# Ordering of the GpSimd condition-weight block builds, the table-dependent weight loads and the second-layer constant wait in the two-layer routed FFN kernel

A Trainium2 kernel in raw Bass, reviewed for correctness before it was run.

## The reference

~~~python
import numpy as np
import jax
import jax.numpy as jnp
def _softmax(x, axis=-1):
    return jax.nn.softmax(x, axis=axis)
def _gelu(x):
    return jax.nn.gelu(x, approximate=True)
def _silu(x):
    return jax.nn.silu(x)
def _sigmoid(x):
    return jax.nn.sigmoid(x)
def _layernorm(x, axis=-1, eps=1e-05):
    m = jnp.mean(x, axis=axis, keepdims=True)
    v = jnp.var(x, axis=axis, keepdims=True)
    return (x - m) / jnp.sqrt(v + eps)
def _scatter_add(tgt, idx, src, axis=0):
    return tgt.at[idx].add(src)
def _segment_sum(src, seg, n):
    return jax.ops.segment_sum(src, seg, n)
kernel_name = 'mk_adaln_ffn_d2_seqx_r4_892973'
def setup_inputs(seed: int=0):
    np.random.seed(seed)
    _w = jnp.asarray
    def _rec_inputs():
        import jax
        import jax.numpy as jnp
        _rk = jax.random.key(seed)
        x = -7.109e-05 + 0.9999 * jax.random.normal(jax.random.fold_in(_rk, 1), (64, 64, 1024), jnp.float32)
        _lenS = 64 - jax.random.randint(jax.random.fold_in(_rk, 7), (64,), 0, max(1, 64 // 4) + 1, jnp.int32)
        _lenS2 = 64 - jax.random.randint(jax.random.fold_in(_rk, 8), (64,), 0, max(1, 64 // 4) + 1, jnp.int32)
        itok_B_0_15 = jax.random.randint(jax.random.fold_in(_rk, 11), (64,), 0, 16, jnp.int32)
        itok_B_1_14 = jax.random.randint(jax.random.fold_in(_rk, 12), (64,), 1, 15, jnp.int32)
        return (x, itok_B_0_15, itok_B_1_14)
    x, itok_B_0_15, itok_B_1_14 = _rec_inputs()
    def _L0_cond_setup():
        import jax, jax.numpy as jnp
        import numpy as np
        B, C, T = (64, 64, 1024)
        S, D = (16, 64)
        key = jax.random.key(seed)
        k1, k2, k3 = jax.random.split(key, 3)
        x = jax.random.normal(k1, (B, C, T), dtype=jnp.float32)
        condition = jax.random.randint(k2, (B,), 0, S, dtype=jnp.int64)
        bound = float(np.sqrt(6.0 / C))
        weights = jax.random.uniform(k3, (S, C, D), dtype=jnp.float32, minval=-bound, maxval=bound)
        return {'x': x, 'condition': condition, 'weights': weights}
    _L0_cond_all = _L0_cond_setup()
    _L0_cond_in = {k: v for k, v in _L0_cond_all.items() if k in ('weights',)}
    del _L0_cond_all
    def _L0_ffn_setup():
        import jax, jax.numpy as jnp
        import numpy as np
        B_, S, D = (4, 1024, 1024)
        E, R, O = (8, 16, 1024)
        TOP_K = 2
        SCALING = 8.0 / R
        key = jax.random.key(seed)
        ks = jax.random.split(key, 5)
        x = jax.random.normal(ks[0], (B_, S, D), dtype=jnp.float32)
        router_w = jax.random.normal(ks[1], (E, D), dtype=jnp.float32) * (1.0 / np.sqrt(D))
        router_b = jax.random.normal(ks[2], (E,), dtype=jnp.float32) * 0.01
        A = jax.random.normal(ks[3], (E, R, D), dtype=jnp.float32) * (1.0 / np.sqrt(D))
        Bm = jax.random.normal(ks[4], (E, O, R), dtype=jnp.float32) * 0.02
        return {'x': x, 'router_w': router_w, 'router_b': router_b, 'A': A, 'Bm': Bm}
    _L0_ffn_all = _L0_ffn_setup()
    _L0_ffn_in = {k: v for k, v in _L0_ffn_all.items() if k in ('router_w', 'router_b', 'A', 'Bm')}
    del _L0_ffn_all
    def _L1_cond_setup():
        import jax, jax.numpy as jnp
        import numpy as np
        B, S, D_IN = (8, 512, 1024)
        A, D_OUT = (16, 1024)
        key = jax.random.key(seed)
        k1, k2, k3 = jax.random.split(key, 3)
        x = jax.random.normal(k1, (B, S, D_IN), dtype=jnp.float32)
        weight = jax.random.normal(k2, (A, D_OUT, D_IN), dtype=jnp.float32) * 0.02
        adapter_ids = jax.random.randint(k3, (B,), 0, A, dtype=jnp.int64)
        return {'x': x, 'weight': weight, 'adapter_ids': adapter_ids}
    _L1_cond_all = _L1_cond_setup()
    _L1_cond_in = {k: v for k, v in _L1_cond_all.items() if k in ('weight',)}
    del _L1_cond_all
    def _L1_ffn_setup():
        import jax, jax.numpy as jnp
        import numpy as np
        TOP_K = 2
        SCALING = 32.0 / 64.0
        key = jax.random.key(seed)
        ks = jax.random.split(key, 6)
        Bsz, S, Din, Dout, R, E = (4, 512, 1024, 1024, 64, 16)
        x = jax.random.normal(ks[0], (Bsz, S, Din), dtype=jnp.float32)
        base_w = jax.random.normal(ks[1], (Dout, Din), dtype=jnp.float32) * 0.02
        base_b = jax.random.normal(ks[2], (Dout,), dtype=jnp.float32) * 0.02
        A = jax.random.normal(ks[3], (R, Din), dtype=jnp.float32) * (1.0 / np.sqrt(Din))
        B = jax.random.normal(ks[4], (E, Dout, R), dtype=jnp.float32) * 0.02
        router_w = jax.random.normal(ks[5], (E, Din), dtype=jnp.float32) * 0.02
        return {'x': x, 'base_w': base_w, 'base_b': base_b, 'A': A, 'B': B, 'router_w': router_w}
    _L1_ffn_all = _L1_ffn_setup()
    _L1_ffn_in = {k: v for k, v in _L1_ffn_all.items() if k in ('base_w', 'base_b', 'A', 'B', 'router_w')}
    del _L1_ffn_all
    return {'x': x, 'itok_B_0_15': itok_B_0_15, 'itok_B_1_14': itok_B_1_14, 'L0_cond_weights': _L0_cond_in['weights'], 'L0_ffn_router_w': _L0_ffn_in['router_w'], 'L0_ffn_router_b': _L0_ffn_in['router_b'], 'L0_ffn_A': _L0_ffn_in['A'], 'L0_ffn_Bm': _L0_ffn_in['Bm'], 'L1_cond_weight': _L1_cond_in['weight'], 'L1_ffn_base_w': _L1_ffn_in['base_w'], 'L1_ffn_base_b': _L1_ffn_in['base_b'], 'L1_ffn_A': _L1_ffn_in['A'], 'L1_ffn_B': _L1_ffn_in['B'], 'L1_ffn_router_w': _L1_ffn_in['router_w']}
def reference(x, itok_B_0_15, itok_B_1_14, L0_cond_weights, L0_ffn_router_w, L0_ffn_router_b, L0_ffn_A, L0_ffn_Bm, L1_cond_weight, L1_ffn_base_w, L1_ffn_base_b, L1_ffn_A, L1_ffn_B, L1_ffn_router_w):
    import jax
    import jax.numpy as jnp
    def _L0_cond_ref(x, condition, weights):
        import jax, jax.numpy as jnp
        import numpy as np
        B, C, T = (64, 64, 1024)
        S, D = (16, 64)
        W = weights[condition]
        return jnp.einsum('bct,bcd->bdt', x, W)
    def _L0_ffn_ref(x, router_w, router_b, A, Bm):
        import jax, jax.numpy as jnp
        import numpy as np
        B_, S, D = (4, 1024, 1024)
        E, R, O = (8, 16, 1024)
        TOP_K = 2
        SCALING = 8.0 / R
        flat = x.reshape(-1, x.shape[-1])
        N = flat.shape[0]
        logits = flat @ router_w.T + router_b
        probs = jax.nn.softmax(logits, axis=-1)
        topv, topi = jax.lax.top_k(probs, TOP_K)
        gates = topv / jnp.sum(topv, axis=-1, keepdims=True)
        w = jnp.zeros((N, E), dtype=flat.dtype).at[jnp.arange(N)[:, None], topi].add(gates)
        h = jnp.einsum('nd,erd->ner', flat, A)
        hw = h * w[:, :, None]
        out = jnp.einsum('ner,eor->no', hw, Bm) * SCALING
        return out.reshape(*x.shape[:-1], O)
    def _L1_cond_ref(x, weight, adapter_ids):
        import jax, jax.numpy as jnp
        import numpy as np
        B, S, D_IN = (8, 512, 1024)
        A, D_OUT = (16, 1024)
        w = weight[adapter_ids]
        return jnp.einsum('bij,bkj->bik', x, w)
    def _L1_ffn_ref(x, base_w, base_b, A, B, router_w):
        import jax, jax.numpy as jnp
        import numpy as np
        TOP_K = 2
        SCALING = 32.0 / 64.0
        base_out = jnp.einsum('bsi,oi->bso', x, base_w) + base_b
        res_hidden = jnp.einsum('bsi,ri->bsr', x, A)
        logits = jnp.einsum('bsi,ei->bse', x, router_w)
        probs = jax.nn.softmax(logits, axis=-1)
        topw, topi = jax.lax.top_k(probs, TOP_K)
        topw = topw / (jnp.sum(topw, axis=-1, keepdims=True) + 1e-06)
        num_experts = B.shape[0]
        combine = jnp.sum(jax.nn.one_hot(topi, num_experts, dtype=x.dtype) * topw[..., None], axis=-2)
        delta = jnp.einsum('bse,bsr,eor->bso', combine, res_hidden, B)
        return base_out + delta * SCALING
    x = x + _L0_ffn_ref(_L0_cond_ref(x, itok_B_0_15, L0_cond_weights), L0_ffn_router_w, L0_ffn_router_b, L0_ffn_A, L0_ffn_Bm)
    x = x + _L1_ffn_ref(_L1_cond_ref(x, L1_cond_weight, itok_B_1_14), L1_ffn_base_w, L1_ffn_base_b, L1_ffn_A, L1_ffn_B, L1_ffn_router_w)
    return x
_drawn_inputs = setup_inputs
def setup_inputs(seed=0):
    import zlib
    import numpy as np
    out = dict(_drawn_inputs(seed))
    spreads = {}
    factors = {'L0_ffn_router_b': 64.0, 'L1_ffn_base_b': 3.013}
    for name, (base, spread) in spreads.items():
        noise = np.random.default_rng([zlib.crc32(name.encode()), seed]).standard_normal(out[name].shape)
        drawn = base * np.exp(spread * noise) if base else spread * noise
        out[name] = jnp.asarray(drawn.astype(out[name].dtype))
    for name, factor in factors.items():
        out[name] = (out[name] * factor).astype(out[name].dtype)
    return out
~~~

## The kernel before

This version deadlocked:

~~~text
DeadlockException: Deadlock detected!
simulate(): machine quiescent with 18 timeline(s) still parked — deadlock:
  core 0 I-1485: parked on SemWait { wait: SyncWait { sync_type: semaphore, id: 130, ant_name: Some("yz_done"), wait_mode: sem_ge_imm, wait_value: Some(3), wait_reg: None }, receive_overhead_ns: 7 }
  core 0 I-1487: parked on DeviceAcquire { device: Engine { engine: DVE, component: WAIT_STAGE }, role: OTHER, parts: DeviceParts { mask: 65535, mode: 0 } }
  core 0 I-1489: parked on DeviceAcquire { device: Engine { engine: DVE, component: WAIT_STAGE }, role: OTHER, parts: DeviceParts { mask: 65535, mode: 0 } }
  core 0 I-1491: parked on DeviceAcquire { device: Engine { engine: DVE, component: WAIT_STAGE }, role: OTHER, parts: DeviceParts { mask: 65535, mode: 0 } }
  core 0 I-1493: parked on DeviceAcquire { device: Engine { engine: DVE, component: WAIT_STAGE }, role: OTHER, parts: DeviceParts { mask: 65535, mode: 0 } }
  core 0 I-1495: parked on DeviceAcquire { device: Engine { engine: DVE, component: WAIT_STAGE }, role: OTHER, parts: DeviceParts { mask: 65535, mode: 0 } }
  core 0 I-1497: parked on DeviceAcquire { device: Engine { engine: DVE, component: WAIT_STAGE }, role: OTHER, parts: DeviceParts { mask: 65535, mode: 0 } }
  core 0 I-1499: parked on DeviceAcquire { device: Engine { engine: DVE, component: WAIT_STAGE }, role: OTHER, parts: DeviceParts { mask: 65535, mode: 0 } }
[cut]
~~~

Parts that the change does not touch are left out, as marked.

~~~python
from contextlib import ExitStack
import concourse.bass as bass
from concourse import mybir
F32 = mybir.dt.float32
F32R = mybir.dt.float32r
I32 = mybir.dt.int32
ALU = mybir.AluOpType
ACT = mybir.ActivationFunctionType
AX = mybir.AxisListType
P = 128
NB, C, D = 64, 64, 1024
KC = D // P
NW = 16
E0, R0 = 8, 16
E1, R1 = 16, 64
Z0 = E0 + E0 * R0
Z1 = R1 + E1
GB = 4
GR = GB * C
GT = GR // P
NG = NB // GB
RING = 4
PAIRS_MAX = (NB + NW) // 2
SLOTS = 2 * PAIRS_MAX + 16
DUMMY = NB
BIG = 3.0e38
T_LOAD, T_STORE, T_ADAPTER = 0, SLOTS, 2 * SLOTS
T_START = T_ADAPTER + NW + 1
T_USED = T_START + NW + 2
T_LAST = T_USED + 1
T_END = T_LAST + NW + 1
# ... lines 32 to 42 left out
def build(nc, xT, id0, id1, w0, p0T, rb0, b0T, w1T, baseT, q1T, bias1, out):
    x1s = nc.dram_tensor("x1_scratch", (NB, P, KC * C), F32, kind="Internal").ap()
    y1s = nc.dram_tensor("y1_scratch", (DUMMY + SLOTS, C, D), F32, kind="Internal").ap()
    ctx = ExitStack()
    with ctx:
        def sem(name):
            return ctx.enter_context(nc.semaphore(name))
        def sb(stack, name, shape, dt=F32):
            return stack.enter_context(nc.sbuf_tensor(name, shape, dt))
# ... lines 52 to 65 left out
        sv = sb(consts, "sv", [P, 8, GT])
        with ExitStack() as s:
            xg = [sb(s, f"xg{i}", [P, KC, GR]) for i in range(RING)]
            x1g = [sb(s, "x1g0", [P, GB, KC, C])]
            p0 = sb(s, "p0", [P, KC, Z0])
# ... lines 71 to 78 left out
        base_lo = sb(ctx, "base_lo", [P, KC, D], F32R)
        with ExitStack() as s:
            raw = sb(s, "raw", [P, KC, D])
            b0_hi = sb(s, "b0_hi", [P, D], F32R)
            b0_lo = sb(s, "b0_lo", [P, D], F32R)
            h0_hi = sb(s, "h0_hi", [P, GR], F32R)
            h0_lo = sb(s, "h0_lo", [P, GR], F32R)
            with ExitStack() as s0:
                x1g.append(sb(s0, "x1g1", [P, GB, KC, C]))
            xp = sb(s, "xp", [P, 2, 2, KC, C])
            xp_hi = sb(s, "xp_hi", [P, KC, P], F32R)
            xp_lo = sb(s, "xp_lo", [P, KC, P], F32R)
            yp = sb(s, "yp", [P, D])
        with ExitStack() as s:
            yn = sb(s, "yn", [P, GT, D])
            xr = sb(s, "xr", [P, GB, KC, C])
# ... lines 95 to 104 left out
        psum = ctx.enter_context(nc.psum_tensor("psum", [P, 8 * 512], F32))
# ... lines 106 to 111 left out
        raw_in = [sem(f"raw_in{i}") for i in range(KC)]
        xg_in = [sem(f"xg_in{i}") for i in range(RING)]
        x1_out = [sem(f"x1_out{i}") for i in range(2)]
        iota_done = sem("iota_done")
# ... lines 116 to 123 left out
        const_split_hi = sem("const_split_hi")
        const_split = sem("const_split")
        blk_zero = sem("blk_zero")
        blk_ready = sem("blk_ready")
        z_done = sem("z_done")
        z_copied = sem("z_copied")
        yz_done = sem("yz_done")
        shift0 = sem("shift0")
        exp0 = sem("exp0")
# ... lines 133 to 141 left out
        base_lo_done = sem("base_lo_done")
        xp_in = sem("xp_in")
        xp_hi_done = sem("xp_hi_done")
        xp_lo_done = sem("xp_lo_done")
        mm_done = sem("mm_done")
        yp_act = sem("yp_act")
# ... lines 148 to 161 left out
        ct_done = sem("ct_done")
        combT_ready = sem("combT_ready")
        bc_done = sem("bc_done")
        hwt_ready = sem("hwt_ready")
        hw_hi_done = sem("hw_hi_done")
        hw_lo_done = sem("hw_lo_done")
        acc_done = sem("acc_done")
        out_added = sem("out_added")
        out_stored = sem("out_stored")
        iota_f = idx[:, 0:96]
        part_f = idx[:, 96:97]
        id_f = idx[0:NB, 97:98]
        q_f = idx[0:NB, 98:99]
        even_f = idx[0:NB, 99:100]
        first_f = idx[0:NB, 100:101]
        slot_f = idx[0:NB, 101:102]
        pos_b = idx[0:NB, 102:103]
        np_f = idx[0:NW, 103:104]
        used_f = idx[0:NW, 104:105]
        rank_f = idx[0:NW, 105:106]
        pos_f = idx[0:NW, 106:107]
        part16_f = idx[0:NW, 107:108]
        count_f = idx[0:NW, 108:109]
        ones_f = idx[0:NB, 128:192]
        hot_f = idx[0:NB, 192:208]
        hot_even_f = idx[0:NB, 208:224]
        tmp_f = idx[0:NB, 224:288]
        before_f = idx[0:NB, 288:352]
        m_f = idx[0:NB, 352:352 + SLOTS]
        r_f = idx[0:NW, 448:448 + NW + 1]
        g_f = idx[0:NW, 480:480 + NW + 2]
        rows_f = idx[0:1, 512:512 + T_END]
        slot_iota = idx[0:1, 760:760 + SLOTS]
        cmp_f = idx[0:NW, 760:776]
        eq_f = idx[0:NW, 776:792]
        iota_i = idx[:, 860:956].bitcast(I32)
        part_i = idx[:, 956:957].bitcast(I32)
        id_i = idx[0:NB, 957:958].bitcast(I32)
        id_row_i = idx[0:NW, 960:1024].bitcast(I32)
        hotT_f = idx[0:NW, 1024:1088]
        npw_f = idx[0:NW, 1088:1152]
        prefix_ps = bank(7)[0:NB, 0:16]
        npb_ps = bank(7)[0:NB, 16:32]
        npc_ps = bank(7)[0:NW, 32:33]
        pos_ps = bank(7)[0:NB, 33:34]
        start_ps = bank(7)[0:NB, 34:34 + NW + 2]
        rows_ps = bank(7)[0:1, 64:64 + T_LAST]
        fill_ps = bank(7)[0:1, 320:320 + SLOTS]
        block = ctx.enter_context(nc.Block())
        def w_used(e):
            return e.value_load(table[0:1, T_USED:T_USED + 1], min_val=1, max_val=NW)
        def start_of(e, u):
            return e.value_load(table[0:1, bass.ds(T_START + u, 1)], min_val=0, max_val=PAIRS_MAX)
        def xp_of(j, ks):
            return xp[:, bass.ds(j % 2, 1), :, ks, :].rearrange("p a b i c -> p (a b) i c")
        def last_of(e, u):
            return e.value_load(table[0:1, bass.ds(T_LAST + u, 1)], min_val=0, max_val=PAIRS_MAX - 1)
        @block.sync
        def _(sp):
            def load_x(g, slot):
                sp.dma_start(xg[slot][:, :, :], xT[bass.ds(g, 1), :, :, :].rearrange("g p i r -> p (g i) r")
                             ).then_inc(xg_in[slot], 16)
            sp.dma_start(p0[:, :, :], p0T).then_inc(p0_in, 16)
            for g in range(RING):
                load_x(g, g)
            def store_x(g, slot):
                sp.wait_ge(x1_added, 4 * g + 4)
                sp.dma_start(x1s[bass.ds(g * GB, GB), :, :].rearrange("b p (i c) -> p b i c", c=C),
                             x1g[slot % 2][:, :, :, :]).then_inc(x1_out[slot % 2], 16)
            with sp.Fori(0, NG // RING - 1) as t:
                g0 = t * RING
                for s in range(RING):
                    store_x(g0 + s, s)
                    load_x(g0 + s + RING, s)
            for s in range(RING):
                store_x(NG - RING + s, s)
            for s in range(2):
                sp.wait_ge(x1_out[s], 16 + 16 * (NG // 2))
            sp.wait_ge(table_ready, 1)
            def load_pair(j):
                for h in range(2):
                    b = sp.value_load(table[0:1, bass.ds(T_LOAD + 2 * j + h, 1)], min_val=0, max_val=NB - 1)
                    sp.dma_start(xp[:, bass.ds(j % 2, 1), h, :, :].rearrange("p a i c -> p (a i) c"),
                                   x1s[bass.ds(b, 1), :, :].rearrange("b p (i c) -> p (b i) c", c=C)
                                   ).then_inc(xp_in, 16)
            load_pair(0)
            sp.wait_ge(xp_in, 32)
            load_pair(1)
            used = w_used(sp)
            total = start_of(sp, used)
            with sp.Fori(0, total) as j:
                split, landed = sp.snap(2 * j + 2), sp.snap(32 * j + 64)
                sp.wait_ge(xp_lo_done, split)
                sp.wait_ge(xp_in, landed)
                load_pair(j + 2)
                sp.wait_ge(yp_act, j + 1)
                sp.wait_ge(yp_dve, j + 1)
                for h in range(2):
                    b = sp.value_load(table[0:1, bass.ds(T_STORE + 2 * j + h, 1)],
                                        min_val=0, max_val=DUMMY + SLOTS - 1)
                    sp.dma_start(y1s[bass.ds(b, 1), :, :].rearrange("b c k -> (b c) k"),
                                   yp[h * C:(h + 1) * C, :]).then_inc(yp_out, 16)
            sp.wait_ge(yp_out, total * 32 + 32)
            sp.wait_ge(w_lo_done, used * KC + KC)
            sp.wait_ge(xp_lo_done, total * 2 + 2)
            sp.wait_ge(xp_in, total * 32 + 64)
            def load_group(g):
                sp.dma_start(yn[:, :, :], y1s[bass.ds(g * GB, GB), :, :].rearrange("(m b) c k -> (b c) m k", m=GT)
                             ).then_inc(yn_in, 16)
            def load_xr(g):
                sp.dma_start(xr[:, :, :, :], x1s[bass.ds(g * GB, GB), :, :].rearrange("b p (i c) -> p b i c", c=C)
                             ).then_inc(xr_in, 16)
            def store_out(g):
                sp.wait_ge(out_added, (g + 1) * KC)
                sp.dma_start(out[bass.ds(g * GB, GB), :, :].rearrange("b p (i c) -> p b i c", c=C),
                             xr[:, :, :, :]).then_inc(out_stored, 16)
                sp.wait_ge(out_stored, (g + 1) * 16)
            load_group(0)
            load_xr(0)
            with sp.Fori(0, NG - 1) as g:
                sp.wait_ge(yT_done, (g + 1) * 4)
                load_group(g + 1)
                store_out(g)
                load_xr(g + 1)
            store_out(NG - 1)
        @block.gpsimd
        def _(pool):
            pool.iota(iota_i, pattern=[[1, 96]], base=0, channel_multiplier=0).then_inc(iota_done, 1)
            pool.iota(part_i, pattern=[[0, 1]], base=0, channel_multiplier=1).then_inc(iota_done, 1)
            pool.memset(yp[0:1, 0:1], 0.0).then_inc(yp_out, 32)
            for s in range(2):
                pool.memset(x1g[s][0:1, 0, 0, 0:1], 0.0).then_inc(x1_out[s], 16)
            pool.memset(ident[:, :], 0.0).then_inc(ident_done, 1)
            pool.wait_ge(ident_done, 1)
            pool.affine_select(out=ident[:, :], in_=ident[:, :], compare_op=ALU.not_equal, fill=1.0,
                               base=0, pattern=[[-1, P]], channel_multiplier=1).then_inc(ident_done, 1)
            for s in range(2):
                pool.memset(w0blk[s][:, :, :], 0.0).then_inc(blk_zero, 1)
            pool.wait_ge(blk_zero, 2)
            pool.wait_ge(const_in, 16 * 9)
            def w0_block(g, slot):
                for m in range(GT):
                    for h in range(2):
                        a = pool.value_load(ids0[0:1, bass.ds(g * GB + m * 2 + h, 1)], min_val=0, max_val=NW - 1)
                        last = pool.tensor_copy(w0blk[slot][h * C:(h + 1) * C, m, h * C:(h + 1) * C],
                                                w0tab[h * C:(h + 1) * C, bass.ds(a * C, C)])
                        last.then_inc(blk_ready, 1)
            for g in range(2):
                w0_block(g, g)
            pool.wait_ge(table_ready, 1)
            a0 = pool.value_load(table[0:1, T_ADAPTER:T_ADAPTER + 1], min_val=0, max_val=NW)
            for i in range(KC):
                pool.dma_start(raw[:, i, :], w1T[bass.ds(a0, 1), i, :, :].rearrange("a p k -> p (a k)")
                             ).then_inc(raw_in[i], 16)
            with pool.Fori(1, NG // 2) as t:
                g0 = t * 2
                for s in range(2):
                    pool.wait_ge(yz_done, g0 + s - 1)
                    w0_block(g0 + s, s)
            for i in range(KC):
                pool.wait_ge(w_hi_done, i + 1)
                pool.tensor_tensor(w_lo[:, i, :], raw[:, i, :], w_hi[:, i, :].bitcast(F32), ALU.subtract
                                   ).then_inc(w_lo_done, 1)
                pool.wait_ge(w_lo_done, i + 1)
                pool.dma_start(raw[:, i, :], baseT[i, :, :]).then_inc(raw_in[i], 16)
            used = w_used(pool)
            with pool.Fori(1, used + 1) as u:
                a = pool.value_load(table[0:1, bass.ds(T_ADAPTER + u, 1)], min_val=0, max_val=NW)
                for i in range(KC):
                    pool.wait_ge(base_lo_done, i + 1)
                    pool.wait_ge(w_lo_done, u * KC - KC + i + 1)
                    pool.dma_start(raw[:, i, :], w1T[bass.ds(a, 1), i, :, :].rearrange("a p k -> p (a k)")
                                 ).then_inc(raw_in[i], 16)
        @block.scalar
        def _(act):
            act.dma_start(id_i, id1.rearrange("(b a) -> b a", a=1)).then_inc(const_in, 16)
            act.dma_start(id_row_i, id1.partition_broadcast(NW)).then_inc(const_in, 16)
            act.dma_start(ids0[0:1, :], id0.rearrange("(a b) -> a b", a=1)).then_inc(const_in, 16)
            for h in range(2):
                act.dma_start(w0tab[h * C:(h + 1) * C, :], w0).then_inc(const_in, 16)
            act.dma_start(rbias[:, :], rb0.partition_broadcast(P)).then_inc(const_in, 16)
            act.dma_start(b0raw[:, :], b0T).then_inc(const_in, 16)
            act.dma_start(q1raw[:, :, :], q1T).then_inc(const_in, 16)
            act.dma_start(bias[:, :], bias1).then_inc(const_in, 16)
            def w_high(i, n_in):
                act.wait_ge(raw_in[i], n_in)
                act.activation(w_hi[:, i, :], raw[:, i, :], ACT.Copy).then_inc(w_hi_done, 1)
            def z_copy(g):
                act.wait_ge(z_done, g + 1)
                act.activation(zsb[:, :, :], z_ps, ACT.Copy).then_inc(z_copied, 1)
            def group0(g, last=False):
                act.wait_ge(shift0, g + 1)
                act.activation(sm[:, 1, :, 0:E0], sm[:, 0, :, 0:E0], ACT.Exp).then_inc(exp0, 1)
                if not last:
                    z_copy(g + 1)
                act.wait_ge(h0T_done, g + 1)
                act.activation(h0_hi[:, :], h0T_ps, ACT.Copy).then_inc(h0_hi_done, 1)
            z_copy(0)
            act.wait_ge(const_in, 16 * 9)
            act.activation(b0_hi[:, :], b0raw[:, :], ACT.Copy).then_inc(const_split_hi, 1)
            act.activation(q_hi[:, :, :], q1raw[:, :, :], ACT.Copy).then_inc(const_split_hi, 1)
            with act.Fori(0, NG - RING) as g:
                group0(g)
            for s in range(RING):
                for i in (2 * s, 2 * s + 1):
                    w_high(i, 16)
                group0(NG - RING + s, last=s == RING - 1)
            def x_high(j, half):
                ks = slice(half * KC // 2, (half + 1) * KC // 2)
                act.wait_ge(xp_in, 32 * j + 32)
                act.activation(xp_hi[:, ks, :].rearrange("p i (b c) -> p b i c", b=2), xp_of(j, ks),
                               ACT.Copy).then_inc(xp_hi_done, 1)
            def step(j, u_next=None):
                for i in range(KC):
                    act.wait_ge(mm_done, KC * j + i + 1)
                    if u_next is not None:
                        act.wait_ge(raw_in[i], 16 * u_next + 32)
                        act.activation(w_hi[:, i, :], raw[:, i, :], ACT.Copy).then_inc(w_hi_done, 1)
                    if i == KC // 2 - 1:
                        x_high(j + 1, 0)
                x_high(j + 1, 1)
                act.wait_ge(yp_out, 32 * j + 32)
                act.activation(yp[:, 0:512], psum[:, bass.ds(((j % 2) * 2 + 3) * 512, 512)],
                               ACT.Copy).then_inc(yp_act, 1)
            x_high(0, 0)
            x_high(0, 1)
            for s in range(2):
                act.wait_ge(x1_out[s], 16 + 16 * (NG // 2))
            for i in range(KC):
                act.wait_ge(raw_in[i], 32)
                act.activation(base_hi[:, i, :], raw[:, i, :], ACT.Copy).then_inc(base_hi_done, 1)
            act.wait_ge(table_ready, 1)
            used = w_used(act)
            with act.Fori(0, used) as u:
                first = start_of(act, u)
                last = last_of(act, u)
                with act.If(last > first):
                    with act.Fori(first, last) as j:
                        step(j)
                with act.Else():
                    act.nop()
                step(last, u + 1)
            def y_high(g):
                for q in range(4):
                    act.wait_ge(yT_done, 4 * g + q + 1)
                    act.activation(y_hi[:, 2 * q:2 * q + 2, :], bank(4 + q % 2).rearrange("p (i r) -> p i r", i=2),
                                   ACT.Copy).then_inc(y_hi_done, 1)
            def rh_copy(g):
                act.wait_ge(rh_done, g + 1)
                act.activation(lgT[:, :], bank(6)[R1:Z1, 0:GR], ACT.Copy).then_inc(rh_copied, 1)
# ... lines 412 to 424 left out
            rh_copy(0)
            with act.Fori(0, NG - 1) as g:
                group1(g)
                act.wait_ge(base_done, g + 1)
                y_high(g + 1)
                rh_copy(g + 1)
            group1(NG - 1)
        @block.vector
        def _(dve):
# ... lines 434 to 493 left out
            def second_layer_constants():
# ... lines 495 to 499 left out
                link(dve.tensor_copy(sel[:, :, :].rearrange("q j (h r) -> q (j h) r", r=R1),
                                     bcast(tmp_f[0:2 * E1, 0:E1], 2, R1)))
                tt(q_lo[:, :, :], q1raw[:, :, :], q_hi[:, :, :].bitcast(F32), ALU.subtract).then_inc(const_split, 1)
            def gates(link, n, desc, shift_sem, exp_sem, turn, eps):
                T = sm[:, :, :, 0:n]
# ... lines 505 to 529 left out
            def gates0(g):
                ln = Chain(dve, gate_chain, g * CH0)
                dve.wait_ge(yz_done, g + 1)
                ln(tt(sm[:, 2, :, 0:E0], yz_ps[:, :, 0:E0], bcast(rbias[:, :], 1, GT), ALU.add))
                w = gates(ln, E0, desc0, shift0, exp0, g + 1, None)
# ... lines 535 to 557 left out
            dve.wait_ge(const_split_hi, 1)
            tt(b0_lo[:, :], b0raw[:, :], b0_hi[:, :].bitcast(F32), ALU.subtract).then_inc(const_split, 1)
            gates0(0)
            hidden_low(0)
# ... lines 562 to 565 left out
            second_layer_constants()
            with dve.Fori(1, NG // RING - 1) as t:
                for s in range(RING):
                    step0(t * RING + s, s)
            for s in range(RING - 1):
                step0(NG - RING + s, s)
            add_x(NG - 1, RING - 1)
            def w_low(n, i):
                dve.wait_ge(w_hi_done, n * KC + i + 1)
                tt(w_lo[:, i, :], raw[:, i, :], w_hi[:, i, :].bitcast(F32), ALU.subtract).then_inc(w_lo_done, 1)
            def x_low(j, half):
                ks = slice(half * KC // 2, (half + 1) * KC // 2)
                dve.wait_ge(xp_hi_done, 2 * j + half + 1)
                tt(xp_lo[:, ks, :].rearrange("p i (b c) -> p b i c", b=2), xp_of(j, ks),
                   xp_hi[:, ks, :].bitcast(F32).rearrange("p i (b c) -> p b i c", b=2), ALU.subtract
                   ).then_inc(xp_lo_done, 1)
            def step(j, u_next=None):
                for i in range(KC):
# ... lines 584 to 599 left out
            used = w_used(dve)
            with dve.Fori(0, used) as u:
                first = start_of(dve, u)
                last = last_of(dve, u)
                with dve.If(last > first):
                    with dve.Fori(first, last) as j:
                        step(j)
                with dve.Else():
                    dve.nop()
                step(last, u + 1)
# ... lines 610 to 614 left out
            CH1 = 19
            chain_b = NG * CH0
            def group1(g):
                ln = Chain(dve, gate_chain, chain_b + g * CH1)
# ... lines 619 to 638 left out
            def sums(g, q):
                for o in (2 * q, 2 * q + 1):
                    dve.wait_ge(acc_done, 4 * g + q + 1)
                    X = xr[:, :, o, :]
                    dve.scalar_tensor_tensor(out=X, in0=psum[:, o * GR:(o + 1) * GR].rearrange("p (b c) -> p b c", b=GB),
                                             scalar=bias[:, o:o + 1], in1=X, op0=ALU.add, op1=ALU.add
                                             ).then_inc(out_added, 1)
            y_low(0)
            with dve.Fori(0, NG - 1) as g:
                group1(g)
                dve.wait_ge(xr_in, 16 * g + 16)
                for q in range(4):
                    dve.wait_ge(y_hi_done, 4 * g + 4 + q + 1)
                    tt(y_lo[:, 2 * q:2 * q + 2, :], bank(4 + q % 2).rearrange("p (i r) -> p i r", i=2),
                       y_hi[:, 2 * q:2 * q + 2, :].bitcast(F32), ALU.subtract).then_inc(y_lo_done, 1)
                    sums(g, q)
            group1(NG - 1)
            dve.wait_ge(xr_in, 16 * NG)
            for q in range(4):
                sums(NG - 1, q)
        @block.tensor
        def _(pe):
            mm = pe.matmul
            def index_sums(n):
                pe.wait_ge(idx_dve, n)
                if n == 1:
                    last = mm(prefix_ps, before_f, hot_f, start=True, stop=True)
                elif n == 2:
                    mm(npb_ps, ones_f, hot_even_f, start=True, stop=True)
                    last = mm(npc_ps, hot_f, even_f, start=True, stop=True)
                elif n == 3:
                    mm(pos_ps, hotT_f, pos_f, start=True, stop=True)
                    last = mm(start_ps, npw_f, g_f, start=True, stop=True)
                else:
                    mm(rows_ps[:, T_LOAD:T_STORE], part_f[0:NB, :], m_f, start=True, stop=True)
                    mm(rows_ps[:, T_STORE:T_ADAPTER], part_f[0:NB, :], m_f, start=True, stop=True)
                    mm(rows_ps[:, T_ADAPTER:T_START], part16_f, r_f, start=True, stop=True)
                    mm(rows_ps[:, T_START:T_USED], np_f, g_f, start=True, stop=True)
                    mm(rows_ps[:, T_USED:T_LAST], used_f, ones_f[0:NW, 0:1], start=True, stop=True)
                    last = mm(fill_ps, ones_f[:, 0:1], m_f, start=True, stop=True)
                last.then_inc(idx_pe, 1)
            def split_product(out, a_hi, a_lo, b_hi, b_lo, start, stop):
                mm(out, a_hi, b_hi, start=start, stop=False, skip_group_check=True)
                mm(out, a_hi, b_lo, start=False, stop=False, skip_group_check=True)
                return mm(out, a_lo, b_hi, start=False, stop=stop, skip_group_check=True)
            def z_of(g, slot):
                pe.wait_ge(xg_in[slot], (g + RING - slot) * (16 // RING))
                if not (isinstance(g, int) and g == 0):
                    pe.wait_ge(z_copied, g)
                for m in range(GT):
                    for i in range(KC):
                        last = mm(z_ps[:, m, :], xg[slot][:, i, m * P:(m + 1) * P], p0[:, i, :],
                                  start=i == 0, stop=i == KC - 1)
                last.then_inc(z_done, 1)
            def y_of(g, slot):
                pe.wait_ge(z_copied, g + 1)
                pe.wait_ge(blk_ready, 4 * g + 4)
                if not (isinstance(g, int) and g == 0):
                    pe.wait_ge(hw0_ready, 2 * g)
                for m in range(GT):
                    last = mm(yz_ps[:, m, :], w0blk[slot % 2][:, m, :], zsb[:, m, :], start=True, stop=True)
                last.then_inc(yz_done, 1)
            def group0(g, slot, last_group=False):
                if not last_group:
                    z_of(g + 1, (slot + 1) % RING)
                pe.wait_ge(hw0_ready, 2 * g + 2)
                if not (isinstance(g, int) and g == 0):
                    pe.wait_ge(h0_lo_done, g)
                for m in range(GT):
                    last = pe.transpose(h0T_ps[:, m * P:(m + 1) * P], hw0[:, m, :], ident[:, :])
                last.then_inc(h0T_done, 1)
                if not last_group:
                    y_of(g + 1, slot + 1)
                pe.wait_ge(h0_lo_done, g + 1)
                for q in range(4):
                    if not (isinstance(g, int) and g == 0):
                        pe.wait_ge(x1_added, 4 * g + q - 3)
                    for i in (2 * q, 2 * q + 1):
                        o = bank(3 + q)[:, (i % 2) * GR:(i % 2 + 1) * GR]
                        last = split_product(o, b0_hi[:, i * P:(i + 1) * P], b0_lo[:, i * P:(i + 1) * P],
                                             h0_hi[:, :], h0_lo[:, :], i % 2 == 0, i % 2 == 1)
                    last.then_inc(o_done, 1)
            pe.wait_ge(p0_in, 16)
            z_of(0, 0)
            y_of(0, 0)
            pe.wait_ge(ident_done, 2)
            for s in range(RING):
                if s == 0:
                    pe.wait_ge(const_split, 1)
                group0(s, s)
                index_sums(s + 1)
            pe.wait_ge(const_split, 2)
            with pe.Fori(1, NG // RING - 1) as t:
                g0 = t * RING
                for s in range(RING):
                    group0(g0 + s, s)
            for s in range(RING):
                group0(NG - RING + s, s, last_group=s == RING - 1)
            pe.wait_ge(x1_added, 4 * NG)
            pe.wait_ge(table_ready, 1)
            used = w_used(pe)
            with pe.Fori(0, used) as u:
                first = start_of(pe, u)
                end = start_of(pe, u + 1)
                with pe.Fori(first, end) as j:
                    for i in range(KC):
                        if i % (KC // 2) == 0:
                            pe.wait_ge(xp_lo_done, 2 * j + i // (KC // 2) + 1)
                        pe.wait_ge(w_lo_done, u * KC + i + 1)
                        for h in range(2):
                            hs = slice(h * 512, (h + 1) * 512)
                            last = split_product(psum[:, bass.ds(((j % 2) * 2 + 3 + h) * 512, 512)],
                                                 xp_hi[:, i, :], xp_lo[:, i, :],
                                                 w_hi[:, i, hs], w_lo[:, i, hs], i == 0, i == KC - 1)
                        last.then_inc(mm_done, 1)
            def transposes(g, q):
                if q == 0:
                    pe.wait_ge(yn_in, 16 * g + 16)
                if not (isinstance(g, int) and g == 0 and q < 2):
                    pe.wait_ge(y_lo_done, 4 * g + q - 1)
                for i in range(2):
                    for m in range(GT):
                        last = pe.transpose(bank(4 + q % 2)[:, (i * GT + m) * P:(i * GT + m + 1) * P],
                                            yn[:, m, (2 * q + i) * P:(2 * q + i + 1) * P], ident[:, :])
                last.then_inc(yT_done, 1)
            def rh_of(g):
                pe.wait_ge(y_lo_done, 4 * g + 4)
                for i in range(KC):
                    last = split_product(bank(6)[0:Z1, 0:GR], q_hi[:, i, :], q_lo[:, i, :],
                                         y_hi[:, i, :], y_lo[:, i, :], i == 0, i == KC - 1)
                last.then_inc(rh_done, 1)
            def acc(o):
                return psum[:, o * GR:(o + 1) * GR]
            def spread_gates(g, j):
                if j == 0:
                    pe.wait_ge(combT_ready, g + 1)
                if j >= 2:
                    pe.wait_ge(hwt_ready, KC * g + j - 1)
                mm(bank(4 + j % 2)[:, 0:GR], sel[:, j, :], combT[:, :], start=True, stop=True).then_inc(bc_done, 1)
            def group1(g, last_group=False):
                for o in range(KC):
                    if o % 2 == 0 and not (isinstance(g, int) and g == 0):
                        pe.wait_ge(out_added, KC * g - KC + o + 2)
                    for k in range(KC):
                        ws = slice(o * P, (o + 1) * P)
                        if o == 0 and k == KC - 1:
                            pe.wait_ge(rh_copied, 3 * g + 3)
                        last = split_product(acc(o), base_hi[:, k, ws], base_lo[:, k, ws],
                                             y_hi[:, k, :], y_lo[:, k, :], k == 0 and o % 2 == 0, False)
                        if o >= KC // 2 and k % (KC // 2) == 0:
                            spread_gates(g, 2 * (o - KC // 2) + k // (KC // 2))
                    if o == 0:
                        for m in range(GT):
                            t = pe.transpose(bank(7)[:, m * E1:(m + 1) * E1], lgT[:, m * P:(m + 1) * P],
                                             ident[0:E1, 0:E1])
                        t.then_inc(lt_done, 1)
                    if o == 3:
                        pe.wait_ge(comb_ready, 2 * g + 2)
                        for m in range(GT):
                            t = pe.transpose(bank(7)[0:2 * E1, m * P:(m + 1) * P], comb[:, m, :], ident[:, :])
                        t.then_inc(ct_done, 1)
                last.then_inc(base_done, 1)
                for o in range(KC):
                    for k in range(KC):
                        ws = slice(o * P, (o + 1) * P)
                        if o == 0:
                            pe.wait_ge(hw_lo_done, KC * g + k + 1)
                        last = split_product(acc(o), w_hi[:, k, ws], w_lo[:, k, ws],
                                             hw_hi[:, k, :], hw_lo[:, k, :], False, k == KC - 1)
                    if o % 2 == 1:
                        last.then_inc(acc_done, 1)
                    elif not last_group:
                        transposes(g + 1, o // 2)
                if not last_group:
                    rh_of(g + 1)
            total = start_of(pe, used)
            pe.wait_ge(yp_act, total)
            pe.wait_ge(yp_dve, total)
            pe.wait_ge(base_lo_done, KC)
            for q in range(4):
                transposes(0, q)
            rh_of(0)
            pe.wait_ge(w_lo_done, used * KC + KC)
            group1(0)
            with pe.Fori(1, NG - 1) as g:
                group1(g)
            group1(NG - 1, last_group=True)
def kernel(**inputs):
    import numpy as np
    import concourse.bacc as bacc
    from concourse.bass_utils import run_bass_kernel_spmd
    a = {k: np.asarray(v) for k, v in inputs.items()}
    chunked = lambda m: m.reshape(KC, P, -1).transpose(1, 0, 2)
    experts_b = a["L1_ffn_B"].transpose(0, 2, 1).reshape(1, E1 * R1, D)
    adapters = a["L1_cond_weight"].transpose(0, 2, 1)
    arrays = {
        "xT": a["x"].reshape(NG, GR, KC, P).transpose(0, 3, 2, 1),
        "id0": a["itok_B_0_15"],
        "id1": a["itok_B_1_14"],
        "w0": a["L0_cond_weights"].transpose(1, 0, 2).reshape(C, NW * C),
        "p0T": chunked(np.concatenate([a["L0_ffn_router_w"], a["L0_ffn_A"].reshape(E0 * R0, D)]).T),
        "rb0": a["L0_ffn_router_b"],
        "b0T": a["L0_ffn_Bm"].transpose(0, 2, 1).reshape(E0 * R0, D),
        "w1T": np.concatenate([adapters, experts_b]).reshape(NW + 1, KC, P, D),
        "baseT": a["L1_ffn_base_w"].T.reshape(KC, P, D),
        "q1T": chunked(np.concatenate([a["L1_ffn_A"], a["L1_ffn_router_w"]]).T),
        "bias1": a["L1_ffn_base_b"].reshape(KC, P).T,
    }
    nc = bacc.Bacc("TRN2", target_bir_lowering=False, num_devices=1)
    feeds, args = {}, []
    for name, array in arrays.items():
        array = np.ascontiguousarray(array)
        feeds[name] = array
        args.append(nc.dram_tensor(name, array.shape, mybir.dt.from_np(array.dtype), kind="ExternalInput").ap())
    out = nc.dram_tensor("out", (NB, P, KC * C), F32, kind="ExternalOutput").ap()
    build(nc, *args, out)
    got = run_bass_kernel_spmd(nc, [feeds], core_ids=[0]).results[0]["out"]
    return got.reshape(NB, P, KC, C).transpose(0, 3, 2, 1).reshape(NB, C, D)
~~~

## The change

The change lets the first four groups run while the adapter pairing table is still being built. GpSimd now builds the block-diagonal condition weights for groups 2 to 5 before it waits for the table, and builds the rest in its loop. TensorE waits for the second-layer split constants only where it first uses them, ahead of the layer-1 `rh_of`. The SyncE pair-load loop states its wait values directly instead of snapping them into registers, and GpSimd waits for its own last block copy before it splits weights.

~~~diff
--- before.py
+++ after.py
@@ -249,11 +249,10 @@
             load_pair(1)
             used = w_used(sp)
             total = start_of(sp, used)
             with sp.Fori(0, total) as j:
-                split, landed = sp.snap(2 * j + 2), sp.snap(32 * j + 64)
-                sp.wait_ge(xp_lo_done, split)
-                sp.wait_ge(xp_in, landed)
+                sp.wait_ge(xp_lo_done, 2 * j + 2)
+                sp.wait_ge(xp_in, (j + 2) * 32)
                 load_pair(j + 2)
                 sp.wait_ge(yp_act, j + 1)
                 sp.wait_ge(yp_dve, j + 1)
                 for h in range(2):
@@ -263,9 +262,9 @@
                                    yp[h * C:(h + 1) * C, :]).then_inc(yp_out, 16)
             sp.wait_ge(yp_out, total * 32 + 32)
             sp.wait_ge(w_lo_done, used * KC + KC)
             sp.wait_ge(xp_lo_done, total * 2 + 2)
-            sp.wait_ge(xp_in, total * 32 + 64)
+            sp.wait_ge(xp_in, (total + 2) * 32)
             def load_group(g):
                 sp.dma_start(yn[:, :, :], y1s[bass.ds(g * GB, GB), :, :].rearrange("(m b) c k -> (b c) m k", m=GT)
                              ).then_inc(yn_in, 16)
             def load_xr(g):
@@ -305,20 +304,24 @@
                         a = pool.value_load(ids0[0:1, bass.ds(g * GB + m * 2 + h, 1)], min_val=0, max_val=NW - 1)
                         last = pool.tensor_copy(w0blk[slot][h * C:(h + 1) * C, m, h * C:(h + 1) * C],
                                                 w0tab[h * C:(h + 1) * C, bass.ds(a * C, C)])
                         last.then_inc(blk_ready, 1)
+            def w0_blocks(t):
+                for s in range(2):
+                    pool.wait_ge(yz_done, 2 * t + s - 1)
+                    w0_block(2 * t + s, s)
             for g in range(2):
                 w0_block(g, g)
+            for t in range(1, RING // 2 + 1):
+                w0_blocks(t)
             pool.wait_ge(table_ready, 1)
             a0 = pool.value_load(table[0:1, T_ADAPTER:T_ADAPTER + 1], min_val=0, max_val=NW)
             for i in range(KC):
                 pool.dma_start(raw[:, i, :], w1T[bass.ds(a0, 1), i, :, :].rearrange("a p k -> p (a k)")
                              ).then_inc(raw_in[i], 16)
-            with pool.Fori(1, NG // 2) as t:
-                g0 = t * 2
-                for s in range(2):
-                    pool.wait_ge(yz_done, g0 + s - 1)
-                    w0_block(g0 + s, s)
+            with pool.Fori(RING // 2 + 1, NG // 2) as t:
+                w0_blocks(t)
+            pool.wait_ge(blk_ready, 4 * NG)
             for i in range(KC):
                 pool.wait_ge(w_hi_done, i + 1)
                 pool.tensor_tensor(w_lo[:, i, :], raw[:, i, :], w_hi[:, i, :].bitcast(F32), ALU.subtract
                                    ).then_inc(w_lo_done, 1)
@@ -726,9 +729,8 @@
                 if s == 0:
                     pe.wait_ge(const_split, 1)
                 group0(s, s)
                 index_sums(s + 1)
-            pe.wait_ge(const_split, 2)
             with pe.Fori(1, NG // RING - 1) as t:
                 g0 = t * RING
                 for s in range(RING):
                     group0(g0 + s, s)
@@ -814,8 +816,9 @@
             total = start_of(pe, used)
             pe.wait_ge(yp_act, total)
             pe.wait_ge(yp_dve, total)
             pe.wait_ge(base_lo_done, KC)
+            pe.wait_ge(const_split, 2)
             for q in range(4):
                 transposes(0, q)
             rh_of(0)
             pe.wait_ge(w_lo_done, used * KC + KC)
~~~

## The check

The check is the build for the chip, then a run in the instruction-level simulator with its race detector on. The run must end, and the outputs must be finite and agree with the reference within bounds. The ways it can end:

A. it passes
B. a data race: two accesses to the same memory (SBUF, PSUM or DRAM) that nothing orders, a PSUM bank conflict among them
C. a semaphore race: a wait that different increments can meet, or an increment or clear that is not ordered with a wait and can change what the wait sees
D. deadlock or hang: instructions wait on each other for ever, whether the build finds the cycle, the simulator stops, or the run times out
E. NaN or inf turns up in an output or on the way
F. wrong values: finite, but they differ from the reference by more than the check allows
G. a read of memory that was never written or still holds another tile's data, or an access out of bounds
H. the build refuses the kernel: no space, an operand or instruction that the hardware rules do not allow, or a check of the builder such as low-precision accumulation
I. the chip stops the program with an error

## The review, before the run

**Startup cycle (highest risk).** The parked instruction waits for `yz_done` 3, the third `y_of`.
- In the old order GpSimd built blocks 0 and 1, then waited on `table_ready`. `y_of(2)` needs `blk_ready` 12, but only 8 existed. The table needs `index_sums(4)`, which follows `group0(3)`.
- Now `w0_blocks(1)` and `w0_blocks(2)` build groups 2 to 5 first, waiting for `yz_done` 1, 2, 3 and 4. `y_of(0)` to `y_of(3)` supply these, the last inside `group0(2)`.
- `group0(3)` runs `y_of(4)`, which needs `blk_ready` 20. Six blocks give 24, which also covers `y_of(5)` in `group0(4)`. Nothing up to `index_sums(4)` now depends on `table_ready`.

**Second possible cycle.** VectorE's first steps sit in omitted lines before `second_layer_constants()`. The later loop bounds imply that `step0(3)` already handles the gates and hidden split of group 4. That needs the `h0T_done` increment of `group0(4)`. TensorE used to wait for `const_split` 2 before that group, although VectorE produces it afterwards. The wait now precedes the first `rh_of(0)`, so this edge is gone.

**Effect of the moved wait.** `q_hi`, `q_lo` and `sel` are first used in `rh_of` and `spread_gates`, both after the new wait. `group0` writes banks 3 to 6 plus the z, yz and h0T areas. Bank 7 holds the index results and is not rewritten before TensorE has passed `table_ready`. No PSUM conflict is visible.

**Block counts and reuse.**
- `w0_block` increments four times. Static groups 0–5 plus `Fori(3, 8)` for groups 6–15 give 64, equal to `4 * NG`. The new self-wait can be met and is never exceeded.
- Block g waits for `yz_done` g−1, so `y_of(g-2)` has finished with that slot. TensorE waits for 4g+4.

**Layer-0 rings.**
- `xg` slots reload after `x1_added`, which follows both the matmul and the add.
- `zsb` is overwritten only after a later `z_of`, issued behind the `y_of` that reads it.
- Output banks wait for `x1_added` 4g+q−3.

**SyncE loop.** `(j + 2) * 32` equals the old `32 * j + 64`. Only one pair is in flight when a later one is issued, so two pairs cannot mix on `xp_in`. Slot j%2 is reloaded after both halves of `x_low(j)`. Final values are total+2 pairs on `xp_in` and 2·total+2 on `xp_lo_done`, as awaited. The same expression form is used in `z_of`, so lowering should hold.

**Weight ring.** `raw` reaches 16, 32, then 48 and up. Each reload follows its consumers through `w_hi_done`, `w_lo_done` or `base_lo_done`. `w_lo_done` has two writers, GpSimd then VectorE. `raw_in` 48 is issued after all eight GpSimd increments, so they cannot mix.

**Layer-1 banks.** Reuse at j+2 is ordered through `xp_lo_done`, behind both evacuations. `yp_out` starts at 32 and adds 32 per pair, matching `32 * j + 32`.

**Bounds and values.** The loads reach index 2·41+1 = 83 of 96. Each split product keeps the three leading terms. The arithmetic is unchanged.

**Least trust.** The omitted VectorE index, table and gate chain deserves the least. Almost everything after group 2 was never reached by the previous run, and the SBUF overlay of `base_lo`, `raw` and the layer-0 buffers is partly hidden. `x1_out`, `yz_done` and `raw_in` waits appear to cover the overlay, but a race there is the main alternative, then another cycle.

A 0.62, B 0.11, C 0.06, D 0.09, E 0.01, F 0.05, G 0.02, H 0.03, I 0.01.

Forecast: A.

## The result

The version passed the check.

## Why

**The old startup cycle.** In the earlier code GpSimd builds blocks 0 and 1, then waits with `pool.wait_ge(table_ready, 1)`, and only afterwards enters the loop that builds block 2. TensorE runs `group0(0)`, `index_sums(1)` and then `group0(1)`. Inside `group0(1)`, `y_of(2)` waits with `pe.wait_ge(blk_ready, 4 * g + 4)` for 12, and `index_sums(4)` comes only after `group0(3)`.

TensorE therefore waits for GpSimd's third block. GpSimd waits for a table whose last sums TensorE has not issued. Two blocks give `blk_ready` 8, and `yz_done` stays at 2. The printed park on `yz_done` 3 agrees: `gates0(2)` waits for `g + 1`, and the next seven timelines shown queue for the DVE wait stage.

**Why the new order gets through.** `for t in range(1, RING // 2 + 1)` builds groups 2 to 5 before the table wait. Their waits, `2 * t + s - 1`, are 1, 2, 3 and 4, supplied by `y_of(0)` to `y_of(3)`. The last block that TensorE needs before `index_sums(4)` is for `y_of(4)` in `group0(3)`, which asks for 20. Six blocks give 24.

- With `range(1, RING // 2)` only 16 would exist, and the same cycle would close at `group0(3)` (not run).
- If the later loop began at `RING // 2`, groups 4 and 5 would be built twice. The count would reach 32 and let `y_of(6)` and `y_of(7)` use the wrong blocks (not run).

**Slot reuse.** Block g goes to slot g % 2 after `yz_done` g − 1, so `y_of(g - 2)` has finished reading that slot. One less in that wait would leave the overwrite unordered (not run). The sixteen groups give 64 increments, exactly what `pool.wait_ge(blk_ready, 4 * NG)` asks for.

**The wait for `const_split` 2.** VectorE gives the second increment in `second_layer_constants()`, which follows lines left out. Counting back from the later loops, those lines should hold `step0(0)` to `step0(3)`, and `step0(3)` should need the fifth `h0T_done`, from `group0(4)`. The old TensorE wait stood before `group0(4)`, so it would have formed a second cycle.

The new place, after `pe.wait_ge(base_lo_done, KC)`, is still ahead of `rh_of(0)`, the first reader of `q_lo`. Placed after `rh_of(0)`, no wait on the `q_lo` write itself would stand before that read. It would rest on waits such as `y_lo_done`, whose increments come from instructions later in VectorE's queue (not run).

**SyncE waits.** `(j + 2) * 32` is the same number as `32 * j + 64`. When `load_pair(j + 2)` is issued, all pairs up to j + 1 have landed, so increments of different pairs cannot mix. `xp_lo_done` at `2 * j + 2` means both halves of slot j % 2 have been read. The run shows that the direct expressions build and work.

**What is not settled.** All the edits ran together. The block counts, the place of `index_sums(4)` after `group0(3)` and the printed park together show that some such GpSimd reorder was necessary, although the lines that raise `table_ready` are left out. That the `const_split` move was necessary is inferred across lines left out. Whether the new `blk_ready` wait on GpSimd was needed for a hazard, and what the removed `snap` calls did, is not shown. The SBUF placement is only partly printed. That it is safe rests on the clean race detector rather than on lines that can be read.

## On a chip

The run used one set of inputs, so other pairings of adapters, and hence other trip counts of the pair loop, were not seen. The second matmul group in each shared bank starts without a clear (`i % 2 == 0` as the start flag). The Trainium skill's page "PSUM — Partial Sum Buffer" supports that, because the first group's start clears the bits of the whole bank, but nothing shown ran it on a chip, and nothing shown compares the rounding of the F32R splits there.

## The review in hindsight

The forecast was right. The step that decided it was the count of `blk_ready` 8, from two blocks, against the 12 that `y_of(2)` needs, followed by 24 against the 20 that `y_of(4)` needs. The review then looked for a second cycle and found the `const_split` edge by working out from the loop bounds what VectorE must already have done.

One sentence is inaccurate: "Only one pair is in flight when a later one is issued". The wait for `(j + 2) * 32` means that no pair is in flight at that point. The conclusion drawn from it still holds, and more strongly.

One unchanged place went unexamined: the shared banks in `group0` and `group1`, where only the even half passes a start flag. It is sound, but a review of PSUM should close it with a line.

## What to carry to other kernels

When a producer loop moves across a wait, count how many items its consumer takes before the event that releases that wait, and compare the count with what is built by then. After one cycle is cut, look for the next wait on the same path, since a run stopped at the first cycle says nothing about later ones. A wait that is moved later must still stand before the first access, read or overwrite, that it guards. A loop split into an unrolled part and a remainder must neither repeat nor skip a trip, because the consumer counts increments and does not see which item gave them.
